# A change to a kernel

A Trainium2 kernel in Tile for eight cores. Each change is traced through the code before it is run; then its result is given, and at the end why.

## The inputs

From the reference program:

~~~python
kernel_name = 'mk_flamingo_gated_d1_seqx_r4_930535'
~~~

The reference program's inputs, by name, type and shape, before any split over the cores:

~~~text
x: bfloat16 [16, 128, 1024]
ctx_4096: bfloat16 [16, 128, 1024]
g_xattn: bfloat16 [1]
g_ffn: bfloat16 [1]
L0_xattn_Wq: bfloat16 [512, 128]
L0_xattn_Wk: bfloat16 [512, 128]
L0_xattn_Wv: bfloat16 [512, 128]
L0_xattn_Wo: bfloat16 [128, 512]
L0_xattn_bo: bfloat16 [128]
L0_xattn_g: bfloat16 [1, 128, 1]
L0_ffn_w_gate: bfloat16 [2752, 1024]
L0_ffn_w_up: bfloat16 [2752, 1024]
L0_ffn_w_down: bfloat16 [1024, 2752]
~~~

## The kernel

This version passes the check below.

~~~python
import numpy as np
from concourse import mybir
from concourse.masks import make_identity
def input_shard_spec():
    ax = ("core_a", "core_b", "hbm")
    return {
        "x": (ax, None, None),
        "ctx_4096": (ax, None, None),
        "L0_ffn_w_gate": (None, ax),
        "L0_ffn_w_up": (None, ax),
        "L0_ffn_w_down": (ax, None),
    }
F32 = mybir.dt.float32
BF = mybir.dt.bfloat16
ACT = mybir.ActivationFunctionType
ALU = mybir.AluOpType
AX = mybir.AxisListType
EPS = 1e-5
NI = 2752
NJ = 43
GU_CHUNKS = [(0, 6), (6, 12), (12, 17), (17, 22)]
D_CHUNKS = [(0, 11), (11, 22)]
GROUPS = [list(range(8))]
def gu_cols(t0, t1):
    return sum(256 if t < 21 else 128 for t in range(t0, t1))
class Sched:
    def __init__(self, caps):
        self.caps = caps
        self.tasks = []
        self.by = {}
        self.arrive = {}
    def data(self, name, t):
        self.arrive[name] = t
    def add(self, name, eng, cost, deps, fn, alloc=(), uses=(), boost=0.0):
        opts = eng if isinstance(eng, dict) else {eng: cost}
        d = dict(name=name, opts=opts, deps=list(deps), fn=fn, alloc=list(alloc), uses=list(uses) + [k for k, _ in alloc], boost=boost, prio=0.0)
        assert name not in self.by, name
        self.tasks.append(d)
        self.by[name] = d
    def cost(self, t, e, start):
        c = t["opts"][e]
        if e == "PE":
            c = c / (1250.0 if start < 44 else 1950.0)
        return c
    def run(self):
        succ = {}
        for t in self.tasks:
            for d in t["deps"]:
                if d not in self.arrive:
                    assert d in self.by, (t["name"], d)
                    succ.setdefault(d, []).append(t["name"])
        memo = {}
        def tail(n):
            if n not in memo:
                t = self.by[n]
                c = min(self.cost(t, e, 100.0) for e in t["opts"]) + 0.25
                memo[n] = c + max([tail(s) for s in succ.get(n, ())], default=0.0)
            return memo[n]
        for t in reversed(self.tasks):
            t["prio"] = tail(t["name"]) + t["boost"]
        users = {}
        tagof = {}
        for t in self.tasks:
            for k, tag in t["alloc"]:
                tagof[k] = tag
            for k in t["uses"]:
                users.setdefault(k, []).append(t["name"])
        left = {k: len(v) for k, v in users.items()}
        lastuse = {k: 0.0 for k in users}
        slots = {tag: [0.0] * n for tag, n in self.caps.items()}
        fin = dict(self.arrive)
        fineng = {}
        free = {}
        todo = list(self.tasks)
        while todo:
            cand = []
            for t in todo:
                if any(d not in fin for d in t["deps"]):
                    continue
                slot_t = 0.0
                ok = True
                need = {}
                for k, tag in t["alloc"]:
                    need[tag] = need.get(tag, 0) + 1
                for tag, n in need.items():
                    s = sorted(slots[tag])
                    if len(s) < n:
                        ok = False
                    else:
                        slot_t = max(slot_t, s[n - 1] + 0.25)
                if not ok:
                    continue
                for e in t["opts"]:
                    r = slot_t
                    for d in t["deps"]:
                        lat = 0.0 if d in self.arrive else (0.13 if fineng.get(d) == e else 0.25)
                        r = max(r, fin[d] + lat)
                    est = max(free.get(e, 0.0), r)
                    cand.append((est, -t["prio"], t, e))
            assert cand, [t["name"] for t in todo][:20]
            m = min(c[0] for c in cand)
            best = min((c for c in cand if c[0] <= m + 0.12), key=lambda c: (c[1], c[0] + self.cost(c[2], c[3], c[0])))
            lk = [c for c in cand if c[3] == best[3] and c[0] <= best[0] + 0.5 and c[1] < best[1] - 100.0]
            if lk:
                best = min(lk, key=lambda c: (c[0], c[1]))
            est, _, t, e = best
            end = est + self.cost(t, e, est)
            free[e] = end
            fin[t["name"]] = end
            fineng[t["name"]] = e
            for k, tag in t["alloc"]:
                slots[tag].remove(min(slots[tag]))
            for k in t["uses"]:
                left[k] -= 1
                lastuse[k] = max(lastuse[k], end)
                if left[k] == 0:
                    slots[tagof[k]].append(lastuse[k])
            todo.remove(t)
            t["fn"](e)
        return max(fin.values())
def kernel(tc, ins, outs):
    nc = tc.nc
    out = outs[0]
    x_d, ctx_d = ins["x"], ins["ctx_4096"]
    wg_d, wu_d, wd_d = ins["L0_ffn_w_gate"], ins["L0_ffn_w_up"], ins["L0_ffn_w_down"]
    I16 = mybir.dt.int16
    from contextlib import ExitStack
    ET = mybir.EngineType
    with ExitStack() as es:
        es.enter_context(tc.manual_schedule(engines={ET.PE, ET.Activation, ET.DVE, ET.Pool, ET.SP}))
        P = es.enter_context(tc.sbuf_pool(name="const", bufs=1))
        PS = es.enter_context(tc.psum_pool(name="ps", bufs=1))
        A_cm = tc.sbuf_pool(name="att", bufs=1)
        A = A_cm.__enter__()
        def ps_mm(name="mm"):
            return PS.tile([128, 512], F32, name=name, tag="mm", bufs=2)
        def ps_big(name="big"):
            return PS.tile([128, 1024], F32, name=name, tag="big", bufs=2)
        def ps_tr(name="tr"):
            return PS.tile([128, 1024], BF, name=name, tag="tr", bufs=2)
        nc.scalar.preload_act_table_set("natural_log_exp_and_others")
        ident = P.tile([128, 128], BF, name="ident")
        make_identity(nc, ident[:])
        raw0 = P.tile([128, 11264], BF, name="raw0", tag="u0")
        raw1 = P.tile([128, 11264], BF, name="raw1", tag="u1")
        gu_n = raw0[:, 0:NJ * 128].rearrange("p (j h) -> p j h", h=128)
        wd_n = raw0[:, NJ * 128:NJ * 128 + NI]
        wk_n = raw1[:, 0:512].rearrange("p (t c) -> p t c", c=128)
        wq_n = raw1[:, 512:1024].rearrange("p (t c) -> p t c", c=128)
        wo_n = raw1[:, 1024:1536]
        wv_n = raw1[0:64, 1536:2560].rearrange("p (t c) -> p t c", c=128)
        woT = raw1[0:64, 2560:3584].rearrange("p (t c) -> p t c", c=128)
        junk = raw1[:, 3584:3584 + 2816]
        junk2 = raw1[:, 6400:6400 + NI]
        xs = P.tile([128, 2, 1024], BF, name="xs")
        cs = P.tile([128, 2, 1024], BF, name="cs")
        bo_r = P.tile([1, 128], BF, name="bo_r")
        g_b = P.tile([128, 1], BF, name="g_b")
        gg_b = P.tile([1, 2], BF, name="gg_b")
        nc.sync.dma_start(out=wk_n, in_=ins["L0_xattn_Wk"].rearrange("(t p) c -> p t c", p=128))
        nc.scalar.dma_start(out=cs[:, 0, :], in_=ctx_d[0, :, :])
        nc.sync.dma_start(out=xs[:, 0, :], in_=x_d[0, :, :])
        nc.scalar.dma_start(out=wq_n, in_=ins["L0_xattn_Wq"].rearrange("(t p) c -> p t c", p=128))
        nc.sync.dma_start(out=gu_n[:, 0:21, :], in_=wg_d[0:2688, :].rearrange("(q j) h -> q j h", j=21))
        nc.sync.dma_start(out=gu_n[:, 21:42, :], in_=wu_d[0:2688, :].rearrange("(q j) h -> q j h", j=21))
        nc.sync.dma_start(out=gu_n[0:64, 42, :], in_=wg_d[2688:2752, :])
        nc.sync.dma_start(out=gu_n[64:128, 42, :], in_=wu_d[2688:2752, :])
        nc.sync.dma_start(out=wd_n, in_=wd_d[:, :])
        nc.sync.dma_start(out=cs[:, 1, :], in_=ctx_d[1, :, :])
        nc.sync.dma_start(out=xs[:, 1, :], in_=x_d[1, :, :])
        nc.gpsimd.dma_start(out=wv_n, in_=ins["L0_xattn_Wv"].rearrange("(h e) c -> e h c", e=64))
        nc.gpsimd.dma_start(out=wo_n, in_=ins["L0_xattn_Wo"][:, :])
        nc.gpsimd.dma_start(out=bo_r[:], in_=ins["L0_xattn_bo"].rearrange("(o p) -> o p", o=1))
        nc.gpsimd.dma_start(out=g_b[:], in_=ins["L0_xattn_g"].rearrange("a p o -> (a p) o"))
        nc.gpsimd.dma_start(out=gg_b[:, 0:1], in_=ins["g_xattn"].rearrange("(p o) -> p o", o=1))
        nc.gpsimd.dma_start(out=gg_b[:, 1:2], in_=ins["g_ffn"].rearrange("(p o) -> p o", o=1))
        ones = P.tile([128, 128], BF, name="ones")
        nc.vector.memset(ones[:], 1.0)
        ones_f = P.tile([128, 128], F32, name="ones_f")
        nc.vector.memset(ones_f[:], 1.0)
        eps_c = P.tile([128, 1], F32, name="eps_c")
        nc.vector.memset(eps_c[:], EPS)
        ln_c = P.tile([128, 1], F32, name="ln_c")
        nc.vector.memset(ln_c[:], float(10.0 * np.log(2.0)))
        blkm = P.tile([16, 16, 64], BF, name="blkm")
        nc.gpsimd.tensor_scalar(blkm[:], ident[0:16, 0:16].unsqueeze(2).to_broadcast([16, 16, 64]), -1.0, None, ALU.mult)
        ones_r = P.tile([1, 512], BF, name="ones_r")
        nc.vector.memset(ones_r[:], 1.0)
        tiny_c = P.tile([128, 1], F32, name="tiny_c")
        nc.vector.memset(tiny_c[:], 1e-26)
        guG = [P.tile([128, 8, gu_cols(a, b)], BF, name=f"guG{i}", tag=f"guG{i}") for i, (a, b) in enumerate(GU_CHUNKS)]
        mine_s = P.tile([1, 4], F32, name="mine_s")
        every_s = P.tile([1, 8, 4], F32, name="every_s")
        guT = P.tile([128, 22, 2, 128], BF, name="guT", tag="guT")
        dT = P.tile([128, 22, 128], BF, name="dT")
        nc.gpsimd.memset(dT[64:128, 21, :], 0.0)
        guf2 = guT[:].rearrange("p t g m -> p (t g m)")
        df = dT[:].rearrange("p t m -> p (t m)")
        cc_cm = tc.collective(replica_groups=GROUPS, shared_outs=[every_s[:]] + [g[:] for g in guG], sems=5)
        cc = cc_cm.__enter__()
        S = cc.sems
        wqT = P.tile([128, 512], BF, name="wqT")
        wkT = P.tile([128, 512], BF, name="wkT")
        U = P.tile([128, 8, 128], BF, name="U")
        x2T = P.tile([128, 2, 8, 128], BF, name="x2T")
        acc = P.tile([128, 4], F32, name="acc")
        acc3 = P.tile([128, 4], F32, name="acc3")
        nc.vector.memset(acc3[:], 0.0)
        scl = P.tile([128, 4], F32, name="scl")
        rcp = P.tile([128, 4], F32, name="rcp")
        sums = P.tile([128, 4], F32, name="sums")
        coef = P.tile([128, 1], F32, name="coef")
        tg = P.tile([128, 2], F32, name="tg")
        cf = P.tile([128, 3], F32, name="cf")
        cff = cf[:, 2:3]
        guf = raw0[:, 0:NJ * 128]
        wdv = wd_n[:, 0:2688].rearrange("h (q j) -> h j q", j=21)
        inter = [None, None]
        inter[0] = P.tile([128, 22, 128], BF, name="inter0")
        K = Sched({"mm": 2, "big": 2, "tr": 2, "ctxT": 1, "ke": 2, "kT": 2, "xn": 1, "mxT": 2, "e": 2, "eT": 2, "sq": 1, "rn": 1, "z": 1, "TT": 1, "MT": 1, "gs": 2, "ysb": 2})
        for n, t in (("wk", 3.0), ("ctx0", 3.5), ("x0", 4.2), ("wq", 3.8), ("gate", 7.1), ("up", 9.9), ("rem", 9.9), ("down", 12.6), ("ctx1", 13.5), ("x1d", 14.3), ("small", 7.0), ("gg", 14.0)):
            K.data(n, t)
        T = {}
        def ev(n=1024):
            return {"ACT": 0.025 + 0.00086 * n}
        def cp(e, dst, srcap):
            if e == "ACT":
                nc.scalar.copy(dst, srcap)
            else:
                nc.vector.tensor_copy(dst, srcap)
        def small_w(nm, src, dst):
            def pe(e):
                T["t" + nm] = pt = ps_tr()
                for t in range(4):
                    nc.tensor.transpose(pt[:, t * 128:(t + 1) * 128], src[:, t, :], ident[:])
            K.add(nm + "tr", "PE", 512, [nm], pe, alloc=[("t" + nm, "tr")])
            K.add(nm + "T", ev(512), 0, [nm + "tr"], lambda e: cp(e, dst[:], T["t" + nm][:, 0:512]), uses=["t" + nm])
        small_w("wk", wk_n, wkT)
        small_w("wq", wq_n, wqT)
        def wo_pe(e):
            T["two"] = pt = ps_tr()
            for h in range(8):
                nc.tensor.transpose(pt[0:64, h * 128:(h + 1) * 128], wo_n[:, h * 64:(h + 1) * 64], ident[:])
        K.add("wotr", "PE", 1024, ["small"], wo_pe, alloc=[("two", "tr")])
        K.add("woT", ev(1024), 0, ["wotr"], lambda e: cp(e, woT.rearrange("p h c -> p (h c)"), T["two"][0:64, :]), uses=["two"])
        def u_pe(hh):
            def f(e):
                T["pu%d" % hh] = pu = ps_mm("pu")
                for h in range(4):
                    nc.tensor.matmul(pu[:, h * 128:(h + 1) * 128], lhsT=wv_n[:, hh * 4 + h, :], rhs=woT[:, hh * 4 + h, :], start=True, stop=True)
            return f
        for hh in range(2):
            K.add("U%dpe" % hh, "PE", 512, ["woT"], u_pe(hh), alloc=[("pu%d" % hh, "mm")])
            K.add("U%d" % hh, {"ACT": 0.48, "DVE": 0.6}, 0, ["U%dpe" % hh],
                  lambda e, hh=hh: cp(e, U[:, hh * 4:hh * 4 + 4, :].rearrange("p h c -> p (h c)"), T["pu%d" % hh][:]), uses=["pu%d" % hh])
        K.add("sg", "ACT", 2.45, ["gate"], lambda e: nc.scalar.activation(junk[:, 0:21 * 128], guf[:, 0:21 * 128], ACT.Abs, accum_out=acc3[:, 0:1]))
        K.add("su", "ACT", 2.45, ["up"], lambda e: nc.scalar.activation(junk[:, 0:21 * 128], guf[:, 21 * 128:42 * 128], ACT.Abs, accum_out=acc3[:, 1:2]))
        K.add("sr", "DVE", 0.2, ["rem"], lambda e: nc.vector.tensor_reduce(out=acc[:, 0:1], in_=guf[:, 42 * 128:], axis=AX.X, op=ALU.add, apply_absolute_value=True))
        K.add("sd", "ACT", 2.5, ["down"], lambda e: nc.scalar.activation(junk2, wd_n, ACT.Abs, accum_out=acc3[:, 2:3]))
        def f_sadd(e):
            nc.vector.tensor_tensor(acc3[0:64, 0:1], acc3[0:64, 0:1], acc[0:64, 0:1], ALU.add)
            nc.vector.tensor_tensor(acc3[64:128, 1:2], acc3[64:128, 1:2], acc[64:128, 0:1], ALU.add)
        K.add("sadd", "DVE", 0.14, ["sg", "su", "sr"], f_sadd)
        def f_ps(e):
            T["ps"] = p = ps_mm("p_s")
            nc.tensor.matmul(p[0:1, 0:4], lhsT=ones_f[:, 0:1], rhs=acc3[:], start=True, stop=True)
        K.add("ps", "PE", 200, ["sadd", "sd"], f_ps, alloc=[("ps", "mm")])
        K.add("mine", "DVE", 0.07, ["ps"], lambda e: nc.vector.tensor_copy(mine_s[:], T["ps"][0:1, 0:4]), uses=["ps"])
        def f_bs(e):
            inc = cc.remote_dma_broadcast_einops(every_s[:], mine_s[:], remote_sem=S[0], repeat="R p f -> S p R f")
            cc.wait_inc(S[0], inc, acquire=[every_s[:]])
        K.add("bs", "Pool", 0.05, ["mine"], f_bs)
        K.add("bsl", "LNK", 3.0, ["bs"], lambda e: None)
        def f_ps2(e):
            T["ps2"] = p = ps_mm("p_s2")
            nc.tensor.matmul(p[:, 0:32], lhsT=ones_f[0:1, :], rhs=every_s[:].rearrange("p r f -> p (r f)"), start=True, stop=True)
        K.add("ps2", "PE", 250, ["bsl"], f_ps2, alloc=[("ps2", "mm")])
        def f_rcp(e):
            nc.vector.tensor_reduce(out=sums[:], in_=T["ps2"][:, 0:32].rearrange("p (r f) -> p f r", f=4), axis=AX.X, op=ALU.add)
            nc.vector.tensor_scalar(scl[:], sums[:], 1.0 / (NI * 1024), None, ALU.mult)
            nc.vector.tensor_scalar(rcp[:], scl[:], EPS, None, ALU.add)
            nc.vector.reciprocal(rcp[:], rcp[:])
        K.add("rcp", "DVE", 0.8, ["ps2"], f_rcp, uses=["ps2"])
        def f_g1(e):
            T["pg"] = p = ps_mm("p_g")
            nc.tensor.matmul(p[:, 0:2], lhsT=ones[0:1, :], rhs=gg_b[:], start=True, stop=True)
        K.add("g1", "PE", 150, ["gg"], f_g1, alloc=[("pgt", "mm")])
        K.add("g2", "ACT", 0.06, ["g1"], lambda e: nc.scalar.activation(tg[:], T["pg"][:, 0:2], ACT.Exp, scale=2.0), uses=["pgt"])
        def f_g3(e):
            nc.vector.tensor_scalar(tg[:], tg[:], 1.0, None, ALU.add)
            nc.vector.reciprocal(tg[:], tg[:])
            nc.vector.tensor_scalar(tg[:], tg[:], -2.0, 1.0, ALU.mult, ALU.add)
            nc.vector.scalar_tensor_tensor(coef[:], tg[:, 0:1], float(np.sqrt(128.0)), g_b[:], ALU.mult, ALU.mult)
        K.add("g3", "DVE", 0.8, ["g2"], f_g3)
        def f_cf(e):
            nc.vector.tensor_tensor(cf[:, 0:1], scl[:, 0:1], scl[:, 1:2], ALU.mult)
            nc.vector.tensor_tensor(cf[:, 1:2], cf[:, 0:1], scl[:, 2:3], ALU.mult)
            nc.vector.tensor_tensor(cf[:, 2:3], cf[:, 1:2], tg[:, 1:2], ALU.mult)
        K.add("cf", "DVE", 0.5, ["rcp", "g3"], f_cf)
        def quant(v, g):
            vi = v.bitcast(I16)
            nc.vector.tensor_scalar(vi, v, rcp[:, g:g + 1], -1.0, ALU.mult, ALU.max)
            nc.vector.tensor_scalar(v, vi, 1.0, None, ALU.min)
        for i, (a, b) in enumerate(GU_CHUNKS):
            bb = min(b, 21)
            for g in range(2):
                nm = "w%d%d" % (i, g)
                def pe(e, nm=nm, a=a, bb=bb, g=g):
                    T[nm] = pt = ps_tr()
                    for j in range(bb - a):
                        nc.tensor.transpose(pt[:, j * 128:(j + 1) * 128], gu_n[:, g * 21 + a + j, :], ident[:])
                def evf(e, nm=nm, a=a, bb=bb, g=g):
                    cp(e, guT[:, a:bb, g, :], T[nm][:, 0:(bb - a) * 128].rearrange("p (j m) -> p j m", m=128))
                K.add(nm + "tr", "PE", (bb - a) * 128, ["up" if g else "gate"], pe, alloc=[(nm, "tr")])
                K.add(nm + "ev", ev((bb - a) * 128), 0, [nm + "tr"], evf, uses=[nm])
                K.add(nm + "q", "DVE", 0.25 + 0.00055 * (bb - a) * 128, [nm + "ev", "rcp"], lambda e, a=a, bb=bb, g=g: quant(guT[:, a:bb, g, :], g))
            qd = ["w%d0q" % i, "w%d1q" % i]
            if b == 22:
                def per(e):
                    T["wr"] = pt = ps_tr()
                    nc.tensor.transpose(pt[:, 0:128], gu_n[:, 42, :], ident[:])
                K.add("wrtr", "PE", 128, ["rem"], per, alloc=[("wr", "tr")])
                K.add("wrev", ev(128), 0, ["wrtr"], lambda e: cp(e, guT[:, 21, 0, :], T["wr"][:, 0:128]), uses=["wr"])
                def qr(e):
                    for g in range(2):
                        quant(guT[:, 21, 0, g * 64:(g + 1) * 64], g)
                K.add("wrq", "DVE", 0.6, ["wrev", "rcp"], qr)
                qd.append("wrq")
            def snd(e, i=i, a=a, b=b):
                inc = cc.remote_dma_broadcast_einops(
                    guG[i][:], guf2[:, a * 256:a * 256 + gu_cols(a, b)], remote_sem=S[1 + i], repeat="R p f -> S p R f")
                cc.wait_inc(S[1 + i], inc, acquire=[guG[i][:]])
                if i == len(GU_CHUNKS) - 1:
                    cc_cm.__exit__(None, None, None)
            K.add("snd%d" % i, "Pool", 0.05, qd + (["snd%d" % (i - 1)] if i else ["bs"]), snd)
            K.add("lnk%d" % i, "LNK", 10.0, ["snd%d" % i], lambda e: None)
        DTR = [(0, 6), (6, 11), (11, 17), (17, 22)]
        for k, (a, b) in enumerate(DTR):
            def pe(e, k=k, a=a, b=b):
                T["d%d" % k] = pt = ps_tr()
                for t in range(a, min(b, 21)):
                    nc.tensor.transpose(pt[:, (t - a) * 128:(t - a + 1) * 128], wdv[:, t, :], ident[:])
                if b == 22:
                    nc.tensor.transpose(pt[0:64, 512:640], wd_n[:, 2688:2752], ident[:])
            def evf(e, k=k, a=a, b=b):
                bb = min(b, 21)
                cp(e, dT[:, a:bb, :].rearrange("p t m -> p (t m)"), T["d%d" % k][:, 0:(bb - a) * 128])
                if b == 22:
                    cp(e, dT[0:64, 21, :], T["d%d" % k][0:64, 512:640])
            K.add("d%dtr" % k, "PE", (b - a) * 128, ["down"], pe, alloc=[("d%d" % k, "tr")])
            K.add("d%dev" % k, ev((b - a) * 128), 0, ["d%dtr" % k], evf, uses=["d%d" % k])
            K.add("d%dq" % k, "DVE", 0.12 + 0.00055 * (b - a) * 128, ["d%dev" % k, "rcp"], lambda e, a=a, b=b: quant(df[:, a * 128:b * 128], 2))
        for t in K.tasks:
            if t["name"][0] == "d":
                t["boost"] -= 200.0
        dG = [None, None]
        ccs = {}
        def d_snd(e):
            for i, (a, b) in enumerate(D_CHUNKS):
                dG[i] = P.tile([128, 8, (b - a) * 128], BF, name=f"dG{i}", tag=f"u{i}")
            cm = tc.collective(replica_groups=GROUPS, shared_outs=[g[:] for g in dG], sems=2)
            c2 = cm.__enter__()
            for i, (a, b) in enumerate(D_CHUNKS):
                inc = c2.remote_dma_broadcast_einops(dG[i][:], df[:, a * 128:b * 128], remote_sem=c2.sems[i], repeat="R p f -> S p R f")
                c2.wait_inc(c2.sems[i], inc, acquire=[dG[i][:]])
            cm.__exit__(None, None, None)
        K.add("dsnd", "Pool", 0.1, ["snd3", "lnk2", "sd", "U0", "U1"] + ["d%dq" % k for k in range(4)] + ["w%d%dev" % (i, g) for i in range(4) for g in range(2)], d_snd)
        K.add("dl0", "LNK", 9.5, ["dsnd", "lnk3"], lambda e: None)
        K.add("dl1", "LNK", 9.5, ["dl0"], lambda e: None)
        def att(b):
            cb = cs[:, b, :]
            xb = xs[:, b, :]
            p = "b%d" % b
            R = {}
            def N(s):
                return p + s
            dctx, dx = ("ctx0", "x0") if b == 0 else ("ctx1", "x1d")
            def f(e):
                R["tc"] = pt = ps_tr()
                R["ctxT"] = A.tile([128, 8, 128], BF, name="ctxT")
                for i in range(8):
                    nc.tensor.transpose(pt[:, i * 128:(i + 1) * 128], cb[:, i * 128:(i + 1) * 128], ident[:])
            K.add(N("ct"), "PE", 1024, [dctx], f, alloc=[(N("tc"), "tr"), (N("ctxT"), "ctxT")])
            def f(e):
                cp(e, R["ctxT"][:].rearrange("p a b -> p (a b)"), R["tc"][:])
            K.add(N("ce"), ev(), 0, [N("ct")], f, uses=[N("tc"), N("ctxT")])
            for t in range(4):
                def k1(e, t=t):
                    if t == 0:
                        R["ksum"] = A.tile([128, 4], F32, name="ksum", bufs=2)
                    R["pk", t] = pk = ps_big("pk")
                    for hf in range(2):
                        nc.tensor.matmul(pk[:, hf * 512:(hf + 1) * 512], lhsT=wkT[:, t * 128:(t + 1) * 128], rhs=cb[:, hf * 512:(hf + 1) * 512], start=True, stop=True)
                def kx(e, t=t):
                    R["nmx", t] = A.tile([128, 1], F32, name="nmx", bufs=2)
                    nc.vector.tensor_reduce(out=R["nmx", t][:], in_=R["pk", t][:], axis=AX.X, op=ALU.max, negate=True)
                def ke(e, t=t):
                    R["ke", t] = A.tile([128, 1024], BF, name="ke", bufs=2)
                    nc.scalar.activation(R["ke", t][:], R["pk", t][:], ACT.Exp, bias=R["nmx", t][:], accum_out=R["ksum"][:, t:t + 1])
                def kt(e, t=t):
                    R["kT", t] = A.tile([128, 8, 128], BF, name="kT", bufs=2)
                    R["tk", t] = pt = ps_tr()
                    for i in range(8):
                        nc.tensor.transpose(pt[:, i * 128:(i + 1) * 128], R["ke", t][:, i * 128:(i + 1) * 128], ident[:])
                def kv(e, t=t):
                    cp(e, R["kT", t][:].rearrange("p i m -> p (i m)"), R["tk", t][:])
                def k3(e, t=t):
                    if t == 0:
                        R["pT"] = ps_mm("pT")
                    for i in range(8):
                        nc.tensor.matmul(R["pT"][:, t * 128:(t + 1) * 128], lhsT=R["ctxT"][:, i, :], rhs=R["kT", t][:, i, :], start=i == 0, stop=i == 7)
                s = str(t)
                K.add(N("k1" + s), "PE", 1024, ["wkT", dctx] + ([N("k1%d" % (t - 1))] if t else []), k1, alloc=[(N("pk" + s), "big")])
                K.add(N("kx" + s), "DVE", 1.13, [N("k1" + s)], kx, uses=[N("pk" + s)])
                K.add(N("ke" + s), "ACT", 1.09, [N("kx" + s)], ke, uses=[N("pk" + s)], alloc=[(N("ke_" + s), "ke")])
                K.add(N("kt" + s), "PE", 1024, [N("ke" + s)], kt, uses=[N("ke_" + s)], alloc=[(N("tk" + s), "tr"), (N("kT_" + s), "kT")])
                K.add(N("kv" + s), ev(), 0, [N("kt" + s)], kv, uses=[N("tk" + s), N("kT_" + s)])
                K.add(N("k3" + s), "PE", 1024, [N("kv" + s), N("ce")] + ([N("k3%d" % (t - 1))] if t else []), k3,
                      uses=[N("kT_" + s), N("ctxT")] + ([N("pT")] if t else []), alloc=[] if t else [(N("pT"), "mm")])
            def f(e):
                R["TT"] = A.tile([128, 512], BF, name="TT")
                cp(e, R["TT"][:], R["pT"][:])
            K.add(N("TT"), {"ACT": 0.48, "DVE": 0.6}, 0, [N("k33")], f, uses=[N("pT")], alloc=[(N("TTt"), "TT")])
            def f(e):
                R["kr"] = A.tile([128, 4], F32, name="kr", bufs=2)
                nc.vector.reciprocal(R["kr"][:], R["ksum"][:])
                nc.vector.tensor_scalar(R["kr"][:], R["kr"][:], 0.125, None, ALU.mult)
            K.add(N("kr"), "DVE", 0.3, [N("ke3")], f)
            def f(e):
                R["pM"] = pM = ps_big("pM")
                for h in range(8):
                    o = (h % 2) * 64
                    nc.tensor.matmul(pM[o:o + 64, (h // 2) * 128:(h // 2 + 1) * 128], lhsT=R["TT"][:, h * 64:(h + 1) * 64], rhs=U[:, h, :], start=True, stop=True)
            K.add(N("M"), "PE", 700, [N("TT"), "U0", "U1"], f, uses=[N("TTt")], alloc=[(N("pM"), "big")])
            def f(e):
                R["MT"] = A.tile([128, 4, 128], BF, name="MT")
                nc.vector.tensor_tensor(R["MT"][:], R["pM"][:, 0:512].rearrange("p (t c) -> p t c", t=4), R["kr"][:].unsqueeze(2).to_broadcast([128, 4, 128]), ALU.mult)
            K.add(N("MT"), "DVE", 0.6, [N("M"), N("kr")], f, uses=[N("pM")], alloc=[(N("MTt"), "MT")])
            def bn(nm):
                def f(e, hf):
                    if hf == 0:
                        R["st" + nm] = A.tile([128, 2, 6], F32, name="st_" + nm, tag="st", bufs=2)
                    nc.vector.bn_stats(R["st" + nm][:, hf, :], xb[:, hf * 512:(hf + 1) * 512])
                return f
            def agg(nm):
                def f(e):
                    R["mv" + nm] = A.tile([128, 2], F32, name="mv_" + nm, tag="mv", bufs=2)
                    nc.vector.bn_aggr(R["mv" + nm][:], R["st" + nm][:].rearrange("p a b -> p (a b)"))
                return f
            def rst(nm):
                def f(e):
                    R["rs" + nm] = rs = A.tile([128, 1], F32, name="rs_" + nm, tag="rs", bufs=2)
                    nc.scalar.activation(rs[:], R["mv" + nm][:, 1:2], ACT.Ln, bias=eps_c[:])
                    nc.scalar.activation(rs[:], rs[:], ACT.Exp, scale=-0.5)
                return f
            bna = bn("a")
            K.add(N("bna"), "DVE", 1.2, [dx], lambda e: (bna(e, 0), bna(e, 1)))
            K.add(N("aga"), "DVE", 0.1, [N("bna")], agg("a"))
            K.add(N("rsa"), "ACT", 0.4, [N("aga")], rst("a"))
            def f(e):
                R["xn"] = A.tile([128, 1024], BF, name="xn")
                nc.vector.tensor_scalar(R["xn"][:], xb, R["mva"][:, 0:1], R["rsa"][:], ALU.subtract, ALU.mult)
            K.add(N("xn"), "DVE", 0.46, [N("rsa")], f, alloc=[(N("xnt"), "xn")])
            for g in range(4):
                def q1(e, g=g):
                    R["pq", g] = pq = ps_big("pq")
                    for i in range(2):
                        n0 = (g * 2 + i) * 128
                        nc.tensor.matmul(pq[:, i * 512:(i + 1) * 512], lhsT=R["xn"][:, n0:n0 + 128], rhs=wqT[:], start=True, stop=True)
                def qx(e, g=g):
                    R["mx", g] = A.tile([128, 16], BF, name="mx", bufs=2)
                    nc.vector.tensor_reduce(out=R["mx", g][:], in_=R["pq", g][:].rearrange("p (h d) -> p h d", d=64), axis=AX.X, op=ALU.max)
                def mt(e, g=g):
                    R["mxT", g] = A.tile([16, 128], BF, name="mxT", bufs=2)
                    R["tm", g] = pt = ps_tr("ptm")
                    nc.tensor.transpose(pt[0:16, 0:128], R["mx", g][:], ident[:])
                def mv(e, g=g):
                    cp(e, R["mxT", g][:], R["tm", g][0:16, 0:128])
                def fo(e, g=g):
                    blk = blkm[:].rearrange("p h d -> p (h d)")
                    for i in range(2):
                        nc.tensor.matmul(R["pq", g][:, i * 512:(i + 1) * 512], lhsT=R["mxT", g][:], rhs=blk[:, i * 512:(i + 1) * 512], start=False, stop=True, skip_group_check=True)
                def qe(e, g=g):
                    R["e", g] = A.tile([128, 16, 64], BF, name="e", bufs=2)
                    nc.scalar.activation(R["e", g][:].rearrange("p h d -> p (h d)"), R["pq", g][:], ACT.Exp)
                def qs(e, g=g):
                    R["s", g] = s = A.tile([128, 16], F32, name="s", bufs=2)
                    nc.vector.tensor_reduce(out=s[:], in_=R["e", g][:], axis=AX.X, op=ALU.add)
                    nc.vector.reciprocal(s[:], s[:])
                def en(e, g=g):
                    eng = nc.gpsimd if e == "Pool" else nc.vector
                    eng.tensor_tensor(R["e", g][:], R["e", g][:], R["s", g][:].unsqueeze(2).to_broadcast([128, 16, 64]), ALU.mult)
                def et(e, g=g):
                    if g % 2 == 0:
                        R["eT", g // 2] = A.tile([128, 4, 4, 128], BF, name="eT", bufs=2)
                    R["te", g] = pt = ps_tr()
                    ptv = pt[:].rearrange("p (t i m) -> p t i m", t=4, i=2)
                    env = R["e", g][:].rearrange("p (i h) d -> p i (h d)", i=2)
                    for i in range(2):
                        for t in range(4):
                            nc.tensor.transpose(ptv[:, t, i, :], env[:, i, t * 128:(t + 1) * 128], ident[:])
                def ee(e, g=g):
                    hf = g // 2
                    k = (g % 2) * 2
                    cp(e, R["eT", hf][:, :, k:k + 2, :], R["te", g][:].rearrange("p (t i m) -> p t i m", t=4, i=2))
                s = str(g)
                pr = str(g - 1)
                K.add(N("q1" + s), "PE", 1024, [N("xn"), "wqT"] + ([N("q1" + pr)] if g else (["b0o11"] if b else [])), q1, uses=[N("xnt")], alloc=[(N("pq" + s), "big")])
                K.add(N("qx" + s), "DVE", 1.13, [N("q1" + s)], qx, uses=[N("pq" + s)])
                K.add(N("mt" + s), "PE", 160, [N("qx" + s)], mt, alloc=[(N("tm" + s), "tr"), (N("mxT" + s), "mxT")])
                K.add(N("mv" + s), {"DVE": 0.13, "ACT": 0.16}, 0, [N("mt" + s)], mv, uses=[N("tm" + s), N("mxT" + s)])
                K.add(N("fo" + s), "PE", 1024, [N("mv" + s)], fo, uses=[N("pq" + s), N("mxT" + s)])
                K.add(N("qe" + s), "ACT", 0.91, [N("fo" + s)], qe, uses=[N("pq" + s)], alloc=[(N("e" + s), "e")])
                K.add(N("qs" + s), "DVE", 1.43, [N("qe" + s)], qs)
                K.add(N("en" + s), {"Pool": 1.85, "DVE": 1.135} if b == 0 else {"DVE": 1.135}, 0, [N("qs" + s)], en)
                K.add(N("et" + s), "PE", 1024, [N("en" + s)], et, uses=[N("e" + s)], alloc=[(N("te" + s), "tr")] + ([] if g % 2 else [(N("eT%d" % (g // 2)), "eT")]))
                K.add(N("ee" + s), ev(), 0, [N("et" + s)] + ([N("ee" + pr)] if g % 2 else []), ee, uses=[N("te" + s), N("eT%d" % (g // 2))])
            bnb = bn("b")
            for hf in range(2):
                sl = slice(hf * 512, (hf + 1) * 512)
                s = str(hf)
                def o1(e, hf=hf):
                    R["po", hf] = po = ps_big("po")
                    nc.tensor.matmul(po[:, 0:512], lhsT=bo_r[:], rhs=ones_r[:], start=True, stop=False)
                    for t in range(4):
                        nc.tensor.matmul(po[:, 0:512], lhsT=R["MT"][:, t, :], rhs=R["eT", hf][:, t, :, :].rearrange("p i m -> p (i m)"), start=False, stop=t == 3)
                def sq(e, hf=hf):
                    R["sq", hf] = A.tile([128, 512], BF, name="sq")
                    nc.scalar.activation(R["sq", hf][:], R["po", hf][:, 0:512], ACT.Square)
                def o2(e, hf=hf):
                    nc.tensor.matmul(R["po", hf][:, 512:1024], lhsT=ones[:], rhs=R["sq", hf][:], start=True, stop=True)
                def le(e, hf=hf):
                    R["rn", hf] = rn = A.tile([128, 512], F32, name="rn")
                    nc.scalar.activation(rn[:], R["po", hf][:, 512:1024], ACT.Ln, scale=float(2.0 ** 20), bias=tiny_c[:])
                    nc.scalar.activation(rn[:], rn[:], ACT.Exp, scale=-0.5, bias=ln_c[:])
                def zz(e, hf=hf):
                    R["z", hf] = A.tile([128, 512], BF, name="z")
                    nc.vector.scalar_tensor_tensor(R["z", hf][:], R["rn", hf][:], 1e12, R["po", hf][:, 0:512], ALU.min, ALU.mult)
                def x1(e, hf=hf, sl=sl):
                    nc.vector.scalar_tensor_tensor(xb[:, sl], R["z", hf][:], coef[:], xb[:, sl], ALU.mult, ALU.add)
                K.add(N("o1" + s), "PE", 2560, [N("ee%d" % (2 * hf)), N("ee%d" % (2 * hf + 1)), N("MT")], o1, uses=[N("eT" + s), N("MTt")], alloc=[(N("po" + s), "big")])
                K.add(N("sq" + s), "ACT", 0.5, [N("o1" + s)], sq, uses=[N("po" + s)], alloc=[(N("sqt" + s), "sq")])
                K.add(N("o2" + s), "PE", 512, [N("sq" + s)], o2, uses=[N("po" + s), N("sqt" + s)])
                K.add(N("le" + s), "ACT", 1.25, [N("o2" + s)], le, uses=[N("po" + s)], alloc=[(N("rnt" + s), "rn")])
                K.add(N("z" + s), "DVE", 0.67, [N("le" + s)], zz, uses=[N("po" + s), N("rnt" + s)], alloc=[(N("zt" + s), "z")])
                K.add(N("x1" + s), "DVE", 0.67, [N("z" + s), "g3"], x1, uses=[N("zt" + s)])
                K.add(N("bnb" + s), "DVE", 0.6, [N("x1" + s)] + ([N("bnb0")] if hf else []), lambda e, hf=hf: bnb(e, hf))
            K.add(N("agb"), "DVE", 0.1, [N("bnb1")], agg("b"))
            K.add(N("rsb"), "ACT", 0.4, [N("agb")], rst("b"))
            def f(e):
                R["x2"] = A.tile([128, 1024], BF, name="x2", tag="ke", bufs=2)
                nc.vector.tensor_scalar(R["x2"][:], xb, R["mvb"][:, 0:1], R["rsb"][:], ALU.subtract, ALU.mult)
            K.add(N("x2"), "DVE", 0.46, [N("rsb")], f, alloc=[(N("x2t"), "ke")])
            def f(e):
                R["tx"] = pt = ps_tr()
                for i in range(8):
                    nc.tensor.transpose(pt[:, i * 128:(i + 1) * 128], R["x2"][:, i * 128:(i + 1) * 128], ident[:])
            K.add(N("xt"), "PE", 1024, [N("x2")], f, uses=[N("x2t")], alloc=[(N("tx"), "tr")])
            K.add(N("xe"), ev(), 0, [N("xt")], lambda e: cp(e, x2T[:, b, :, :].rearrange("p i m -> p (i m)"), R["tx"][:]), uses=[N("tx")])
        for t in K.tasks:
            t["boost"] += 400.0 if t["name"] in ("sg", "su", "sr", "sd", "sadd", "ps", "mine", "bs", "ps2", "rcp") else (100.0 if t["name"] in ("g1", "g2", "g3", "cf") else 250.0)
        n0 = len(K.tasks)
        att(0)
        for t in K.tasks[n0:]:
            t["boost"] += 300.0
        att(1)
        outv = out.rearrange("(r b) c n -> c r b n", b=2)
        def ffn(b):
            p = "f%d" % b
            R = {}
            for t in range(22):
                m = 128 if t < 21 else 64
                ci = next(i for i, (a, bb) in enumerate(GU_CHUNKS) if a <= t < bb)
                a = GU_CHUNKS[ci][0]
                pr, k = t // 2, t % 2
                def gu(e, t=t, m=m, ci=ci, a=a, pr=pr, k=k):
                    if k == 0:
                        R["pg", pr] = ps_mm("pg").rearrange("p (t g m) -> p t g m", t=2, g=2)
                    if t == 0 and b == 1:
                        inter[1] = P.tile([128, 22, 128], BF, name="inter1", tag="guT")
                    pg = R["pg", pr]
                    for g in range(2):
                        c0 = (t - a) * 256 + g * m
                        for hc in range(8):
                            nc.tensor.matmul(pg[0:m, k, g, :], lhsT=guG[ci][:, hc, c0:c0 + m], rhs=x2T[:, b, hc, :], start=hc == 0, stop=hc == 7)
                key = p + "pg%d" % pr
                K.add(p + "gu%d" % t, "PE", 2048, ["b%dxe" % b, "lnk%d" % ci] + ([p + "gu%d" % (t - 1)] if t else []), gu,
                      uses=[key] if k else [], alloc=[] if k else [(key, "mm")])
                if k == 0:
                    continue
                def gs(e, pr=pr):
                    R["gs", pr] = P.tile([128, 2, 128], F32, name="gs", bufs=2)
                    if pr < 10:
                        nc.scalar.copy(R["gs", pr][:], R["pg", pr][:, :, 0, :])
                    else:
                        for kk, mm in enumerate((128, 64)):
                            nc.scalar.copy(R["gs", pr][0:mm, kk, :], R["pg", pr][0:mm, kk, 0, :])
                def mul(e, pr=pr):
                    dst = inter[b]
                    if pr < 10:
                        nc.vector.tensor_tensor(dst[:, 2 * pr:2 * pr + 2, :], R["gs", pr][:], R["pg", pr][:, :, 1, :], ALU.mult)
                    else:
                        for kk, mm in enumerate((128, 64)):
                            nc.vector.tensor_tensor(dst[0:mm, 2 * pr + kk, :], R["gs", pr][0:mm, kk, :], R["pg", pr][0:mm, kk, 1, :], ALU.mult)
                K.add(p + "gs%d" % pr, "ACT", 0.27, [p + "gu%d" % t], gs, uses=[key], alloc=[(p + "gst%d" % pr, "gs")])
                K.add(p + "mu%d" % pr, "DVE", 0.34, [p + "gs%d" % pr], mul, uses=[key, p + "gst%d" % pr])
            def enter(e):
                if b == 0:
                    A_cm.__exit__(None, None, None)
                    T["L"] = es.enter_context(tc.sbuf_pool(name="late", bufs=1, reuse_waits="tile"))
                    R["yG"] = T["L"].tile([128, 2, 8, 512], BF, name="yG0")
                else:
                    R["yG"] = P.tile([128, 2, 8, 512], BF, name="yG1", tag="guG0")
                R["cm"] = tc.collective(replica_groups=GROUPS, shared_outs=[R["yG"][:]], sems=2)
                R["cc"] = R["cm"].__enter__()
            K.add(p + "en", "Pool", 0.05, ["b1xe", "dl1"] if b == 0 else ["f0s1", "f1gu21"], enter)
            for hf in range(2):
                sl = slice(hf * 512, (hf + 1) * 512)
                key = p + "py%d" % hf
                parts = [(0, 4), (4, 8), (8, 11), (11, 15), (15, 19), (19, 22)]
                for i, (ta, tb) in enumerate(parts):
                    def dn(e, hf=hf, ta=ta, tb=tb):
                        if ta == 0:
                            R["py", hf] = ps_mm("py")
                        for t in range(ta, tb):
                            m = 128 if t < 21 else 64
                            ci = 0 if t < D_CHUNKS[0][1] else 1
                            a = D_CHUNKS[ci][0]
                            nc.tensor.matmul(R["py", hf][:], lhsT=inter[b][0:m, t, :],
                                             rhs=dG[ci][0:m, hf * 4:hf * 4 + 4, (t - a) * 128:(t - a + 1) * 128],
                                             start=t == 0, stop=t == 21)
                    dep = [p + "mu%d" % ((tb - 1) // 2), "dl%d" % (0 if tb <= 11 else 1), "b1xe"]
                    dep.append(p + "dn%d_%d" % (hf, i - 1) if i else (p + "dn0_5" if hf else p + "gu21"))
                    K.add(p + "dn%d_%d" % (hf, i), "PE", (tb - ta) * 512, dep, dn, uses=[key] if i else [], alloc=[] if i else [(key, "mm")], boost=(1000.0 if b == 0 else 0.0))
                def yy(e, hf=hf, sl=sl):
                    R["ysb", hf] = T["L"].tile([128, 512], BF, name="ysb", bufs=2)
                    nc.vector.scalar_tensor_tensor(R["ysb", hf][:], R["py", hf][:], cff, xs[:, b, sl], ALU.mult, ALU.add)
                def sn(e, hf=hf, sl=sl):
                    yG, c3 = R["yG"], R["cc"]
                    inc = c3.remote_dma_broadcast_einops(yG[:, hf, :, :], R["ysb", hf][:], remote_sem=c3.sems[hf], repeat="R p f -> S p R f")
                    c3.wait_inc(c3.sems[hf], inc, acquire=[yG[:, hf, :, :]])
                    nc.sync.dma_start(out=outv[:, :, b, sl], in_=yG[:, hf, :, :])
                    if hf == 1:
                        R["cm"].__exit__(None, None, None)
                K.add(p + "y%d" % hf, "DVE", 0.67, [p + "dn%d_5" % hf, "cf", p + "en"], yy, uses=[key])
                K.add(p + "s%d" % hf, "Pool", 0.05, [p + "y%d" % hf, p + "en"], sn)
                K.add(p + "l%d" % hf, "LNK", 8.0, [p + "s%d" % hf], lambda e: None)
        ffn(0)
        ffn(1)
        K.run()
~~~

## The check

Each version is built for the chip and then run in the instruction-level simulator with its race detector on. The run must end, and the outputs must be finite and agree with the reference within bounds. A version can fail by a data race, a semaphore race, a deadlock, NaN or inf, wrong values, a read of memory that it has not written, or a refusal by the build. The simulator fills memory that was never written with NaN and refuses most reads of bytes that still belong to an earlier tile. Tile gives a tile its slot at its first write; tiles of one tag take their slots in the order in which the code first writes them, while other ready work may be reordered; a deadlock over slots is found when the kernel is built.

## Change 1, to the kernel above

~~~diff
--- before.py
+++ after.py
@@ -23,6 +23,7 @@
 GROUPS = [list(range(8))]
 def gu_cols(t0, t1):
     return sum(256 if t < 21 else 128 for t in range(t0, t1))
+HOOK = [None]
 class Sched:
     def __init__(self, caps):
         self.caps = caps
@@ -117,6 +118,8 @@
                     slots[tagof[k]].append(lastuse[k])
             todo.remove(t)
             t["fn"](e)
+            if t["name"] == "b0qs3":
+                HOOK[0]()
         return max(fin.values())
 def kernel(tc, ins, outs):
     nc = tc.nc
@@ -647,4 +650,17 @@
                 K.add(p + "l%d" % hf, "LNK", 8.0, [p + "s%d" % hf], lambda e: None)
         ffn(0)
         ffn(1)
+        fi = P.tile([1, 1], mybir.dt.int32, name="fi")
+        nc.vector.memset(fi[:], 0)
+        scr = P.tile([128, 128], BF, name="scr")
+        def hook():
+            fl = nc.values_load(fi[0:1, 0:1], engines=[ET.PE, ET.Activation, ET.DVE], min_val=0, max_val=1)
+            with tc.If(fl > 0, preferred_fallthrough_block=False):
+                for i in range(6):
+                    pt = ps_tr()
+                    for j in range(8):
+                        nc.tensor.transpose(pt[:, j * 128:(j + 1) * 128], ident[:], ident[:])
+                    nc.scalar.copy(scr[:], pt[:, 0:128])
+                    nc.vector.tensor_copy(scr[:], pt[:, 128:256])
+        HOOK[0] = hook
         K.run()
~~~

### Trace

1. The diff, hunk by hunk.
 - `HOOK = [None]`: a module list, no device state.
 - In `Sched.run`, after `t["fn"](e)`: when the emitted task is `b0qs3`, `HOOK[0]()` runs. This fixes the place in program order.
 - After `ffn(1)`: tile `fi` ([1,1] int32, pool `P`), a DVE memset of it, and tile `scr` ([128,128] BF, pool `P`).
 - `hook`: a register load of `fi` on PE, ACT and DVE, then `tc.If(fl > 0)`. Its body takes six `tr` PSUM tiles, each with eight transposes of `ident`, one ACT copy and one DVE copy to `scr`.
 - `HOOK[0] = hook` stands before `K.run()`.

2. Is `HOOK[0]` set when it is called? `att(0)` adds `K.add(N("qs" + s), ...)` with p = "b0", s = "3", so exactly one task is named `b0qs3`. `HOOK[0] = hook` precedes `K.run()`. The hook runs once and does not alter `free`, `fin`, `slots` or the task order. The order of all old instructions is kept. Closed.

3. Who writes `fi`? `nc.vector.memset(fi[:], 0)` is emitted before `K.run()`, so before the three loads. It is a tracked tile, and Tile makes the semaphores from a DVE write to readers on PE and ACT. DVE's own load is a later read of the same tile and is tracked too. An int32 zero has the bit pattern 0 and lies in `min_val=0, max_val=1`. Then `fl > 0` is false on every core and on all three engines, and the body is skipped everywhere.

4. Are the operands in the body legal? `pt` is BF [128,1024], 2048 bytes, one bank. A transpose writes the input dtype, and `ident` is BF, so the output dtype matches. `ident[:]` as both operands is SBUF. For j = 0, 3, 7 the columns are 0:128, 384:512, 896:1024, all inside 1024. The ACT copy reads columns 0:128 and the DVE copy 128:256, both written. These are PSUM reads to an SBUF output, so the 4-byte PSUM write rule in the Trainium skill's PSUM page does not apply. GpSimd is not used.

5. Can the two copies race? ACT and DVE both read one bank, and the PSUM page counts even two reads by different engines at once as a collision. Both also write all of `scr`, so the write-after-write on the tracked tile `scr` orders DVE after ACT. Tile also serialises same-bank accesses of two engines within a tensor. On the path taken here neither runs. `scr` is never read, so its bytes reach no output.

6. Space. The constant pool in bytes per partition, small tiles padded to 32:
 - raw0 and raw1 45056; xs and cs 8192; ident 256; bo_r, g_b, gg_b 320; ones and ones_f 768; eps, ln, tiny 96; blkm 2048; ones_r 1024: 57760.
 - guG columns 1536+1536+1280+1152 = 5504, times 16 = 88064: 145824.
 - mine_s and every_s 160; guT 11264; dT 5632: 162880.
 - wqT and wkT 2048; U 2048; x2T 4096; eight small tiles 256; inter0 5632; gs 2048: 179008.
 
 `dG`, `inter1` and `yG1` share old tags that are at least as large. The `att` pool: ctxT 2048, ke 4096, kT 4096, TT 1024, MT 1024, xn 2048, mxT 512, e 4096, eT 8192, sq 1024, rn 2048, z 1024, which make 31232, and the small tiles ksum, nmx, kr, st, mv, rs, mx, s 640: 31872. Total 210880. The new tiles take 32 + 256 = 288: 211168. The SBUF page gives about 208 KiB usable, so about 1,600 bytes are left. The late pool needs 16384 + 2048 = 18432, less than `att`. PSUM gains no tag: mm 2, big 4, tr 2 banks stay. It fits, unless `make_identity` keeps a large temporary that is not printed.

7. Does the body get a `tr` slot? This is the serious question. `ps_tr` has `bufs=2`, and the hook does not ask `K`. A slot in `K` counts as given back once all its uses have been emitted (`left[k] == 0`). A transpose emitted before the hook whose eviction comes after it holds a slot across the If. If two such tiles exist, the body's first transpose waits for an ACT copy that follows the If, while ACT sits in the If waiting on PE. That would be a cycle, found at build although the body never runs.

8. What is live when `b0qs3` is emitted? Its own chain: `tm3` was consumed by `mv3`, which precedes `fo3`, `qe3` and `qs3`, so it is not live. `et3` comes after `en3`, which comes after `qs3`, so `te3` does not exist yet. What may be live is one of the `d*` tiles, `b1tc`, a `b1tk` tile or `b0te2`. PE spends about 0.82 us on 1024 columns at 1250 per us, then 0.25 us passes, then ACT evicts. A tile is therefore live for at least about 1.1 us, longer while ACT is busy. ACT has some 30 us of work before this point, so one live tile is likely.

9. Correction to step 8's drift: one live tile does not close a cycle. Slots come from a free pool, so all six `pt` tiles can pass through the free slot, each released by the ACT and DVE copies inside the body. Trip 0 takes the free slot, trip 1 waits for trip 0's two copies, and trip 5 for trip 4's. Only two live tiles fail. `qs3` starts about 0.25 us after `qe3` ends on ACT, and ACT takes a new task at that end. If that task is an eviction, its tile already counts as given back in emission order. Whether both are held depends on the full greedy run of `K`, which cannot be carried exactly here. This stays open as a possible deadlock.

10. Neighbours after the If. The next `tr` transposes on PE must order against releases inside a skipped body. Tile treats an If as one discrete unit and generates all semaphores. The accumulations that may hold PSUM across the hook lie in other banks, and no body instruction executes, so their written-bits stay. Pool is not among the loaded engines, and the body has no Pool instruction, so the sends and the collective are not inside a branch.

11. Weighing. No value changes, and no new memory is read unwritten. The riskiest access is the body's first `pt` write, which needs a free `tr` slot at `b0qs3`. `b0qs3`'s own `tr` tile has been drained (`mv3` before `qs3`) and one free slot suffices for all six trips. A build deadlock with two live `tr` tiles is the only strong rival. A pass is forecast by a narrow margin.

Verdict before the run: it passes the check (chance of passing: 52 in 100).

### Result

The version deadlocked.

~~~text
concourse.bass_interp.DeadlockException: Deadlock detected!
Tile tr_463 (needed by I-462, BassTileConditionalBlock from kernel.py::658) is waiting for a slot of tag 'tr' (without tag= or offset=, a tile's tag is its name) of pool 'ps' (bufs=2); all of that tag's slots are held by tr_421, tr_433.
If the tiles on a line above must be live at the same time, raise bufs= for their tag or give some of them another tag.
Core 0, ins I-529, InstTensorCopy from kernel.py::231 deadlocked waiting for instruction I-462, BassTileConditionalBlock from kernel.py::658 to start in instruction I-529
Core 0, ins I-532, InstMatmult from kernel.py::396 deadlocked waiting for instruction I-462, BassTileConditionalBlock from kernel.py::658 to start in instruction I-532
Core 0, ins I-533, InstMatmult from kernel.py::396 deadlocked waiting for instruction I-532, InstMatmult from kernel.py::396 to start in instruction I-533
Core 0, ins I-535, InstTensorReduce from kernel.py::399 deadlocked waiting for instruction I-462, BassTileConditionalBlock from kernel.py::658 to start in instruction I-535
Core 0, ins I-537, InstTensorCopy from kernel.py::231 deadlocked waiting for instruction I-529, InstTensorCopy from kernel.py::231 to start in instruction I-537
Core 0, ins I-540, InstMatmult from kernel.py::407 deadlocked waiting for instruction I-519, InstMatmult from kernel.py::662 to start in instruction I-540
Core 0, ins I-540, InstMatmult from kernel.py::407 deadlocked waiting for instruction I-533, InstMatmult from kernel.py::396 to start in instruction I-540
Core 0, ins I-541, InstMatmult from kernel.py::407 deadlocked waiting for instruction I-519, InstMatmult from kernel.py::662 to start in instruction I-541
Core 0, ins I-541, InstMatmult from kernel.py::407 deadlocked waiting for instruction I-540, InstMatmult from kernel.py::407 to start in instruction I-541
Core 0, ins I-542, InstMatmult from kernel.py::407 deadlocked waiting for instruction I-519, InstMatmu
~~~

## Trying a fix

Steps 7 and 9 found this fault. tr_421 and tr_433 are the two live `tr` tiles; tr_463 is the body's first tile, needed by I-462, the If. The hook must wait until `slots["tr"]` shows a returned slot; PSUM's eight banks leave no room for another buffer.

~~~diff
--- before.py
+++ after.py
@@ -119,6 +119,7 @@
             todo.remove(t)
             t["fn"](e)
-            if t["name"] == "b0qs3":
+            if HOOK[0] and "b0qs3" in fin and slots["tr"]:
                 HOOK[0]()
+                HOOK[0] = None
         return max(fin.values())
 def kernel(tc, ins, outs):
~~~

The If now follows the first task at or after `b0qs3` whose emission leaves a `tr` slot returned, so that tile's eviction precedes the If. One free slot serves the six tiles in turn if releases inside the body count there. No memory is added. The remaining risk is a body that needs more than one slot at entry, or a fault in the branch that the deadlock hid; both seem less likely than a pass. Chance of passing: 83 in 100.

The patched version deadlocked.

~~~text
concourse.bass_interp.DeadlockException: Deadlock detected!
Tile tr_464 (needed by I-463, BassTileConditionalBlock from kernel.py::659) is waiting for a slot of tag 'tr' (without tag= or offset=, a tile's tag is its name) of pool 'ps' (bufs=2); only 1 of that tag's slots is held (by tr_433), but this control-flow block can't start until as many are free as its body uses.
If the tiles on a line above must be live at the same time, raise bufs= for their tag or give some of them another tag.
Core 0, ins I-532, InstMatmult from kernel.py::397 deadlocked waiting for instruction I-463, BassTileConditionalBlock from kernel.py::659 to start in instruction I-532
Core 0, ins I-533, InstMatmult from kernel.py::397 deadlocked waiting for instruction I-532, InstMatmult from kernel.py::397 to start in instruction I-533
[cut]
~~~

### A second try, on top of the first

The first try's cause was right, but its patch fell short. The hook now follows the return of one slot, and tr_433 still holds the other. The message says that the block I-463 cannot start until as many `tr` slots are free as its body uses. Six `ps_tr()` tiles over `bufs=2` use both, so recycling one slot inside the body does not count, contrary to step 9. tr_433's eviction likely still stands behind the If, which closes the cycle. The test `slots["tr"]` accepts a list of one entry; it must ask for two. `K` appends an entry only when a tile's last use has been emitted, so two entries put every earlier eviction before the If. This keeps the body of six tiles unchanged. The message is cut after I-533.

~~~diff
--- before.py
+++ after.py
@@ -119,5 +119,5 @@
             todo.remove(t)
             t["fn"](e)
-            if HOOK[0] and "b0qs3" in fin and slots["tr"]:
+            if HOOK[0] and "b0qs3" in fin and len(slots["tr"]) == 2:
                 HOOK[0]()
                 HOOK[0] = None
~~~

At the hook no `tr` tile awaits an eviction behind the If, so both slots can be free when the block starts. Such a point must come: after the last `tr` eviction, `b1xe` at the latest, the list has two entries. The hook may therefore run later, perhaps near the FFN, but it still runs once. No memory is added. A hidden fault in the branch itself, in the register loads or beside the open collectives, is the remaining risk. Chance of passing: 86 in 100.

The patched version passed the check.

The run confirms a build without the deadlock and clean simulated outputs; it was not run on a chip. The patch cures the fault but gives up the hook's fixed place after `b0qs3`; where it now stands is not shown. The second forecast's "`b1xe` at the latest" is false: no dependency puts `d3ev` before `b1xe`, though a last `tr` eviction must still come. With one `pt` taken inside the If, above the trip loop, the body would use one slot. That could serve on top of the first try, but not at `b0qs3` itself, where the first message shows both slots held; it is untested. The branch is not taken in the check, so the run says nothing of the body's own instructions.

## Why change 1 failed

At `b0qs3` both `tr` slots were held, by tr_421 and tr_433, so even the body's first tile had none. The rule behind the block is stricter than a wait for that tile: for a tag of which its body uses only new tiles, as `tr` here, a control-flow block starts only when as many slots are free as its body uses, up to `bufs`. It comes from the message of the first try, where one held slot was enough to fail. Six `ps_tr()` tiles over `bufs=2` use both slots, so a single `tr` tile whose eviction stands behind the If already closes the cycle, and slots recycled between the trips do not help. Whether the branch is taken does not matter, because slots are given while the build orders instructions.

Before the change these lines were safe because `K` places a transpose task only when its model has a returned `tr` slot, so the needed eviction is already in front of it. The hook was called outside that accounting. The last patch ties it back in by asking for both entries of `slots["tr"]`.

On a chip. The build stops while the instructions are being ordered, so no program exists and nothing reaches a chip.

The trace in hindsight. Step 7 described the cycle for two live tiles, which is what the run of change 1 met. Step 9 is false where it makes two the least number: "Only two live tiles fail". The first try's run shows that one is enough, since the block needs both slots at entry. Step 9's picture of six tiles passing through one free slot fails for the same reason, and so does step 11's "one free slot suffices for all six trips". Step 8 had already found that "one live tile is likely"; with the right threshold, that estimate alone forecasts the deadlock.

Step 8 also undercounted. It did not use `caps`: `K` allows two `tr` tiles and emits by start time, so PE may run two transposes ahead while ACT is busy. Its list of tiles that may be live leaves out the `w` and `wr` tiles, `two`, and the `b0tc` and `b0tk` tiles, although no dependency of `b0qs3` puts their evictions before the hook. Step 11 then turned an unfinished count into a pass, by a narrow margin.

The patched version needs no count at `b0qs3`: it tests the free slots where the hook is emitted. The claims that hold and decide nothing are that `b0qs3`'s own `tr` tile is drained, in step 8, and that the space suffices, in step 6.

To carry over. When a conditional block is inserted into a stream emitted by a scheduler, count for each tag how many slots its body uses, up to `bufs`, and how many tiles are open at that point with their release still to come behind the block. Where `tc.manual_schedule` makes each engine keep the order written, as here, the two together, counting once a tile that is in both, must not exceed `bufs`, even if the block is never taken; recycling inside the body does not lower the need at entry.
